# Layer norm, softmax attention, routed GELU experts, gating and output projection

A Trainium2 kernel in raw Bass, and a series of changes to it. Each change is traced through the code, then its result is given.

A first phase runs over `NG` groups of 512 tokens: it normalises, routes, projects queries, keys and values, and runs the experts, with each compute engine's work laid out in numbered slots. The attention phase then runs over `NIT` blocks of `HB` = 4 heads. PE computes 16 score products per head into three PSUM banks that are reused in the order of the list `RING`, ACT exponentiates them into `p_sb`, and PE multiplies by the values into `b6`. While one head is processed, the row maxima of the head two places ahead are computed by PE and DVE and split by Pool, and those of the next head are transposed by PE, copied by ACT and loaded by SP as extra rows of `q_st`. Named counting semaphores order everything between engines: `S` and `P` for scores and exponentials, `PV` for value products, `mTc` and `os` for the two other users of the ring banks.

## The inputs

The reference program's inputs, by name, type and shape:

~~~text
L0_attn_z: float32 [4, 1024, 128]
L0_attn_ln_w: float32 [128]
L0_attn_ln_b: float32 [128]
L0_attn_W_qkv: float32 [128, 384]
L0_attn_b_qkv: float32 [384]
L0_attn_W_proj: float32 [128, 128]
L0_attn_b_proj: float32 [128]
L0_ffn_W1: float32 [8, 128, 512]
L0_ffn_b1: float32 [8, 512]
L0_ffn_W2: float32 [8, 512, 128]
L0_ffn_b2: float32 [8, 128]
L0_ffn_Wr: float32 [128, 8]
L0_ffn_br: float32 [8]
~~~

## The kernel

This version passes the check below. Parts that the changes do not touch are left out, as marked.

~~~python
from contextlib import ExitStack
import concourse.bass as bass
from concourse import mybir
ALU = mybir.AluOpType
ACT = mybir.ActivationFunctionType
AX = mybir.AxisListType
F32 = mybir.dt.float32
F32R = mybir.dt.float32r
BF16 = mybir.dt.bfloat16
I32 = mybir.dt.int32
P = 128
TG = 512
TT = TG // P
PARTS = 3
QROWS = 96
SROWS = QROWS + PARTS
VC = 32
EPS = 1e-5
RSQRT_GUESS = 0x5F3759DF
NEWTON = 3
class Chain:
    def __init__(self, eng, sem):
        self.eng, self.sem, self.n = eng, sem, 0
    def mark(self, ins):
        self.n += 1
        ins.then_inc(self.sem, 1)
    def sync(self):
        self.eng.wait_ge(self.sem, self.n)
# ... lines 29 to 37 left out
def attention_and_experts(nc, x, ln_w, ln_b, w_qkv, b_qkv, w_proj, b_proj, w1, b1, w2, b2, w_r, b_r, out):
    B, N, D = x.shape
    E, _, HID = w1.shape
    H = 16
    DH = D // H
    SCALE = float(DH) ** -0.5
    NG = B * N // TG
    HC = HID // P
    HT = E * HC
    KT = N // P
    NT = N // P
    NHEAD = B * H
    HB = 4
    RAW = 8
    NIT = NHEAD // HB
    LAG = 6
    assert D == P and N % TG == 0 and N // TG == 2 and HID % P == 0
    x_g = x.rearrange("b (g t p) d -> (b g) p t d", p=P, t=TT)
    out_g = out.rearrange("b (g t p) d -> (b g) p t d", p=P, t=TT)
    q_dram = nc.dram_tensor("q_parts_dram", (B, D, PARTS, N), BF16, kind="Internal").ap()
    k_dram = nc.dram_tensor("k_parts_dram", (PARTS, B, D, PARTS, N), BF16, kind="Internal").ap()
    w_dram = nc.dram_tensor("expert_w_dram", (NG, TT, E, P), F32, kind="Internal").ap()
    m_dram = nc.dram_tensor("neg_max_dram", (HB, PARTS * NT, P), BF16, kind="Internal").ap()
    q_rows = q_dram.rearrange("b r i t -> (b r i) t")
    k_rows = k_dram.rearrange("j b r i t -> j (b r i) t")
    with ExitStack() as ctx:
        def sb(name, shape, dt=F32, c=ctx):
            return c.enter_context(nc.sbuf_tensor(name, shape, dt))
        def sem(name):
            return ctx.enter_context(nc.semaphore(name))
        xh = sb("xn_t_hi", [P, NG, TG], F32R)
        xl = sb("xn_t_lo", [P, NG, TG], F32R)
        ffn = sb("ffn_t", [P, NG, TG])
        v_sb = sb("v_sb", [P, B * KT, D])
        q_st = sb("q_stack", [P, HB, N], BF16)
        k_st = sb("k_stack", [P, HB, N], BF16)
# ... lines 74 to 107 left out
        rt = fs("router", [P, 6, TT, E])
        rs = fs("router_sum", [P, 2, TT])
        wT = fs("w_t", [TT * E, P])
        rows = acc[0:48, 0:P]
        nmT = wT[0:PARTS * NT, :].bitcast(BF16).rearrange("k (s p) -> k s p", s=2)
        ffn_ctx.close()
        w_raw = ffn
        att_ctx = ExitStack()
        ats = lambda name, shape, dt=F32: sb(name, shape, dt, att_ctx)
        p_sb = ats("p_ring", [P, 4, N])
        v_st = ats("v_stack", [P, HB, KT, VC])
        wp_sb = ats("wp_sb", [P, D])
        o_sb = ats("o_sb", [P, 2, TG])
        o9 = ats("o_sum", [P, 2, NT, DH + 1])
        rden = ats("rden", [P, 2, NT])
        msa = ats("msa", [P, B * NT, D])
        msaT = ats("msa_t", [P, 2, TG])
        y1 = ats("y1", [P, 2, TG])
        y2 = ats("y2", [P, 2, TG])
        x_out = ats("x_out", [P, 2, TT, D])
        att_ctx.close()
        psum = ctx.enter_context(nc.psum_tensor("psum", [P, 8 * TG], F32))
        bank = [psum[:, i * TG:(i + 1) * TG] for i in range(8)]
        wide_banks = [psum[:, (2 + 2 * i) * TG:(4 + 2 * i) * TG] for i in range(2)]
        b5, b6, b7 = bank[5], bank[6], bank[7]
        ring = [bank[0], bank[1], bank[7]]
        RING = [("P", i) for i in range(2 * KT)]
        RING.insert(RING.index(("P", 5)), ("mTc", 0))
        RING.insert(RING.index(("P", 9)), ("os", 0))
        assert len(RING) % len(ring) == 0
        def ring_bank(name, i=0):
            return ring[RING.index((name, i)) % len(ring)]
        C_B1, C_B2 = 0, HT
        C_LNW, C_LNB, C_BQ, C_BK, C_BP = (HT + E + i for i in range(5))
        NROW = HT + E + 5
        def col(i):
            return cols[:, i:i + 1]
        s = {}
        def S(name):
            if name not in s:
                s[name] = sem("s_" + name)
            return s[name]
        for name in ("const w_raw0 w_raw1 w_raw2 w_raw3 w_raw4 w_raw5 w_raw6 w_raw7 w_hi w_lo_v w_lo_p guess nwt rows ident zeros cols_t cols x xn zn t1 t2 "
                     "xnT znT xh xl lg dlt th w wt wT w_st qp_st q k v qf kf p0 r1 p1 qp vd "
                     "h hh h32 hl m2 stt acc gate dve pool "
                     "S P PV M R nmp mT mTc m_st m_ld0 m_ld1 m_ld2 m_ld3 st0 st1 st2 st3 vst oe ot os msa "
                     "wp adve apool tm tmc tp y ya yg tt ty rd tx0 tx1 out0 out1 vinit tdve").split():
            S(name)
        s_wbc = [sem(f"s_wbc{e}") for e in range(E)]
        def wait(eng, name, it, per, k):
            if isinstance(it, int):
                if it * per + k > 0:
                    eng.wait_ge(S(name), it * per + k)
            else:
                eng.wait_ge(S(name), it * per + k)
# ... lines 163 to 168 left out
        def G(t, g):
            return t[:, g, :] if isinstance(g, int) else t[:, bass.ds(g, 1), :].rearrange("p a t -> p (a t)")
        block = ctx.enter_context(nc.Block())
        def expert_phase(eng, experts, pre, first=None, extra=None):
            full = range(HT)
            def body(g, carry=True):
                plans = [(pre(g + 1), 0), (experts(g), 0)]
                if isinstance(g, int) and g == 0:
                    plans.insert(0, (first or {}, 0))
                if carry:
                    plans.insert(0, (experts(g - 1), HT))
                run_slots(full, *plans)
            body(0, carry=False)
            with eng.Fori(1, NG - 1) as g:
                body(g)
            last = NG - 1
            run_slots(full, (experts(last - 1), HT), (extra or {}, 0), (experts(last), 0))
            run_slots(range(LAG), (extra or {}, HT), (experts(last), HT))
        QP_ST = 6 * 16
# ... lines 188 to 198 left out
            def step():
                wait(sp, "t2", g, 1, 0)
                src = x_g[g] if isinstance(g, int) else x_g[bass.ds(g, 1)].rearrange("a p t d -> (a p) t d")
                sp.dma_start(xz[:, :, :], src).then_inc(S("x"), 16)
# ... lines 203 to 209 left out
            def cut(t, bb):
                return t[bb] if isinstance(bb, int) else t[bass.ds(bb, 1)].rearrange("a r i t -> (a r) i t")
            def store_q():
                wait(sp, "qp", g, 2, 1)
                sp.dma_start(cut(q_dram, b)[:, :, tok(half)], qkp[:, 0, :, :]).then_inc(S("qp_st"), 16)
# ... lines 215 to 221 left out
            def tok(hf):
                return slice(hf * TG, (hf + 1) * TG) if isinstance(hf, int) else bass.ds(hf * TG, TG)
            return [store_w], [store_q, store_k]
        def sp_wbc(sp, g, e):
            def step():
                if e == 0:
                    wait(sp, "w_st", g, 16, 16)
                wait(sp, "stt", g, E, e + 1 - E)
                src = w_dram[g, :, e, :] if isinstance(g, int) else \
                    w_dram[bass.ds(g, 1), :, e, :].rearrange("a t p -> (a t) p")
                sp.dma_start(wbc[:, e, :].rearrange("p (t c) -> p t c", t=TT), src.partition_broadcast(P))\
                    .then_inc(s_wbc[e], 16)
# ... lines 234 to 236 left out
            def rows_of(t):
                return t[r0:r0 + DH * PARTS, :] if isinstance(n, int) else t[bass.ds(r0, DH * PARTS), :]
# ... lines 239 to 242 left out
        def sp_att(sp, it, last):
            for u in range(HB):
                m = u + 1
                if not (last and m >= HB):
                    slot, mit = m % HB, it + m // HB
                    wait(sp, "mTc", mit, HB, slot + 1)
                    sp.dma_start(m_dram[slot], nmT[:, slot % 2, :]).then_inc(S("m_st"), 16)
                    wait(sp, "m_st", mit, HB * 16, (slot + 1) * 16)
                    sp.dma_start(q_st[QROWS:SROWS, slot, :],
                                 m_dram[slot].rearrange("(i t) c -> i (t c)", i=PARTS)).then_inc(S(f"m_ld{slot}"), 16)
                if not last:
                    wait(sp, "S", it, HB * 2 * KT, (u + 1) * 2 * KT)
                    sp_stage(sp, (it + 1) * HB + u, u)
        @block.sync
        def _(sp):
# ... lines 258 to 276 left out
            def store_qk(g):
                for f in sp_pre(sp, g)[1]:
                    f()
# ... lines 280 to 283 left out
            def body(g):
# ... lines 285 to 287 left out
                store_qk(g)
                if not (isinstance(g, int) and g == NG - 1):
                    sp_load_x(sp, g + 1)()
                for e in range(E):
# ... lines 292 to 299 left out
            sp.wait_ge(S("qp_st"), NG * QP_ST)
            sp.wait_ge(S("mTc"), 1)
            sp.dma_start(m_dram[0], nmT[:, 0, :]).then_inc(S("m_st"), 16)
            sp.wait_ge(S("m_st"), 16)
# ... lines 304 to 307 left out
            sp_att(sp, 0, False)
            with sp.Fori(1, NIT - 1) as it:
                sp_att(sp, it, False)
            sp_att(sp, NIT - 1, True)
            for g in range(NG):
                k = g % 2
# ... lines 314 to 327 left out
        def _(pool):
# ... lines 329 to 336 left out
                    def step():
                        wait(pool, "p0", g, 2, w + 1)
                        pool.tensor_tensor(qkf[:, w, :], qkf[:, w, :], qkp[:, w, 0, :], ALU.subtract)\
                            .then_inc(S("r1"), 1)
                    return step
                def third(w):
                    def step():
                        wait(pool, "p1", g, 2, w + 1)
                        pool.tensor_tensor(qkp[:, w, 2, :], qkf[:, w, :], qkp[:, w, 1, :], ALU.subtract)\
                            .then_inc(S("qp"), 1)
# ... lines 347 to 361 left out
                def step():
                    y, hv, a = (nwt[:, i, :] for i in (1, 2, 3))
                    wait(pool, "guess", g, 2, k)
                    for n in range(NEWTON):
                        ch.mark(pool.tensor_tensor(a, y, y, ALU.mult))
                        ch.sync()
                        ch.mark(pool.tensor_tensor(a, a, hv, ALU.mult))
                        ch.sync()
                        ch.mark(pool.tensor_scalar(a, a, 1.5, None, ALU.add))
                        if n < NEWTON - 1:
                            ch.sync()
                            ch.mark(pool.tensor_tensor(y, y, a, ALU.mult))
                            ch.sync()
                    ch.end()
                    pool.tensor_tensor(y, y, a, ALU.mult).then_inc(S("nwt"), 1)
                return step
            def experts(g):
                def add(e):
                    def step():
                        wait(pool, "stt", g, E, e + 1)
                        if e > 1:
                            wait(pool, "acc", g, E - 1, e - 1)
                        pool.tensor_tensor(acc[:, :], acc[:, :], prod[:, e % 2, :], ALU.add).then_inc(S("acc"), 1)
                    return step
                return {4 * e + 7: [add(e)] for e in range(1, E - 1)}
            run_slots(range(HT), (pre(0), 0))
            expert_phase(pool, experts, pre,
                         first={n - 3: [lambda n=n: weights_lo(pool, n)] for n in range(RAW, 2 * E)},
                         extra={17: [lambda: neg_parts(0, 0)], HT + 1: [lambda: neg_parts(0, 1)]})
            pool.wait_ge(S("m2"), NG * HT)
            pool.memset(v_st[:, :, :, DH + 1:VC], 0.0).then_inc(S("vinit"), 1)
            pool.memset(v_st[:, :, :, DH:DH + 1], 1.0).then_inc(S("vinit"), 1)
            def stage_v(it, u):
                b, h = it // (H // HB), (it % (H // HB)) * HB + u
                wait(pool, "PV", it, HB * KT // 2, (u + 1 - HB) * KT // 2)
                if isinstance(b, int):
                    src = v_sb[:, b * KT:(b + 1) * KT, h * DH:(h + 1) * DH]
                else:
                    src = v_sb[:, bass.ds(b * KT, KT), bass.ds(h * DH, DH)]
                pool.tensor_copy(v_st[:, u, :, 0:DH], src).then_inc(S("vst"), 1)
            def att(it, first, last):
                for u in range(HB):
                    if not (first and u == 0):
                        stage_v(it, u)
                    m = u + 2
                    if m < HB:
                        neg_parts(it, m)
                    elif not last:
                        neg_parts(it + 1, m - HB)
            pool.wait_ge(S("vd"), NG)
            stage_v(0, 0)
            att(0, True, False)
            with pool.Fori(1, NIT - 1) as it:
                att(it, False, False)
            att(NIT - 1, False, True)
        @block.scalar
        def _(act):
            act.wait_ge(S("cols_t"), 1)
            act.activation(cols[:, 0:NROW], b7[:, 0:NROW], ACT.Copy).then_inc(S("cols"), 1)
            def weights_hi(n):
                e, slot = n // 2, n % RAW
# ... lines 423 to 425 left out
            def pre(g):
# ... lines 427 to 431 left out
                def z_t():
                    if isinstance(g, int) and g == 0:
                        act.wait_ge(S("cols"), 1)
                    wait(act, "t2", g, 1, 1)
# ... lines 436 to 439 left out
                    def step():
                        wait(act, ("q", "k")[w], g, 1, 1)
                        wait(act, "qp", g, 2, w - 1)
                        bk, bias = ((b5, C_BQ), (b6, C_BK))[w]
                        act.activation(qkf[:, w, :], bk[:, :], ACT.Identity, bias=col(bias))\
                            .then_inc(S(("qf", "kf")[w]), 1)
# ... lines 446 to 449 left out
                def w_t():
                    wait(act, "wt", g, 1, 1)
                    wait(act, "w_st", g, 16, 0)
                    act.activation(wT[:, :], b7[0:TT * E, 0:P], ACT.Copy).then_inc(S("wT"), 1)
                return {9: [x_t], 15: [tanh], 18: [z_t], 21: [qk(0)], 22: [qk(1)], 24: [w_t]}
            def experts(g):
                def gelu(i):
                    def step():
                        wait(act, "h", g, HT, i + 1)
                        wait(act, "m2", g, HT, i - 3)
                        e, c = i // HC, i % HC
                        act.activation(hh[:, i % 4, :], bank[i % 2][:, :], ACT.Gelu, bias=col(C_B1 + i))\
                            .then_inc(S("hh"), 1)
                        wait(act, "hl", g, HT, i - 1)
                        act.activation(h32[:, i % 2, :], bank[i % 2][:, :], ACT.Gelu, bias=col(C_B1 + i))\
                            .then_inc(S("h32"), 1)
                    return step
                return {i: [gelu(i)] for i in range(HT)}
            def neg_max_t(it, u, early=False):
                m_tr = (b7 if early else ring_bank("mTc"))[0:PARTS * NT, 0:P // 2].bitcast(BF16)
                wait(act, "mT", it, HB, u + 1)
                wait(act, "m_st", it, HB * 16, (u - 1) * 16)
                act.activation(nmT[:, u % 2, :], m_tr, ACT.Copy).then_inc(S("mTc"), 1)
            def hi(ns):
                return [lambda n=n: weights_hi(n) for n in ns]
            run_slots(range(HT), (pre(0), 0), ({9: hi(range(2)), 12: hi(range(2, RAW))}, 0))
            expert_phase(act, experts, pre, first={n - RAW: hi([n]) for n in range(RAW, 2 * E)},
                         extra={20: [lambda: (wait(act, "w_st", NG, 16, 0), neg_max_t(0, 0, early=True))]})
            def o_copy(it, u):
                wait(act, "PV", it, HB * KT // 2, (u + 1) * KT // 2)
                wait(act, "ot", it, HB, u - 1)
                act.activation(o_sb[:, u % 2, :], b6[:, :], ACT.Copy).then_inc(S("oe"), 1)
            def att(it, first, last):
                for u in range(HB):
                    for i in range(2 * KT):
                        kt, a = i // 2, i % 2
                        wait(act, "S", it, HB * 2 * KT, u * 2 * KT + i + 1)
                        if i % 4 == 0:
                            wait(act, "PV", it, HB * KT // 2, u * KT // 2 + kt // 2 - 1)
                        act.activation(p_sb[:, kt % 4, a * TG:(a + 1) * TG], ring_bank("P", i)[:, :], ACT.Exp,
                                       scale=SCALE).then_inc(S("P"), 1)
                        if i == 3:
                            if u:
                                o_copy(it, u - 1)
                            elif not first:
                                o_copy(it - 1, HB - 1)
                        if i == 4:
                            if u + 1 < HB:
                                neg_max_t(it, u + 1)
                            elif not last:
                                neg_max_t(it + 1, 0)
            att(0, True, False)
            with act.Fori(1, NIT - 1) as it:
                att(it, False, False)
            att(NIT - 1, False, True)
            o_copy(NIT - 1, HB - 1)
            for g in range(NG):
                k = g % 2
                act.activation(ffn[:, g, :], ffn[:, g, :], ACT.Silu).then_inc(S("gate"), 1)
                wait(act, "tm", 0, 0, g + 1)
                wait(act, "tp", 0, 0, g - 1)
                act.activation(msaT[:, k, :], bank[k][:, :], ACT.Copy).then_inc(S("tmc"), 1)
        @block.tensor
        def _(pe):
            pe.wait_ge(S("ident"), 2)
            pe.wait_ge(S("rows"), 6 * 16)
            pe.transpose(b7[:, 0:NROW], rows[0:NROW, :], ident[0:NROW, 0:NROW]).then_inc(S("cols_t"), 1)
            pe.wait_ge(S("const"), 4 * 16)
            def pre(g):
                def t1():
# ... lines 520 to 530 left out
                def logits():
                    wait(pe, "xnT", g, 1, 1)
                    if isinstance(g, int) and g == 0:
                        pe.wait_ge(S("cols"), 1)
                    wait(pe, "vd", g, 1, 0)
                    for t in range(TT):
                        m = pe.matmul(b7[:, t * E:(t + 1) * E], xnT[:, t * P:(t + 1) * P], wr_sb[:, :],
                                      start=True, stop=True)
                    m.then_inc(S("lg"), 1)
                def qk():
                    wait(pe, "znT", g, 1, 1)
                    pe.matmul(b5[:, :], wqkv_sb[:, 0:D], znT[:, :], start=True, stop=True).then_inc(S("q"), 1)
                    pe.matmul(b6[:, :], wqkv_sb[:, D:2 * D], znT[:, :], start=True, stop=True).then_inc(S("k"), 1)
                def w_t():
                    wait(pe, "w", g, 1, 1)
                    pe.transpose(b7[0:TT * E, 0:P], rt[:, 5, :, :].rearrange("p t e -> p (t e)"), ident[:, :])\
                        .then_inc(S("wt"), 1)
                def v():
                    wait(pe, "wT", g, 1, 1)
                    for t in range(TT):
                        m = pe.matmul(b7[:, t * P:(t + 1) * P], znT[:, t * P:(t + 1) * P], wqkv_sb[:, 2 * D:3 * D],
                                      start=True, stop=True)
                    m.then_inc(S("v"), 1)
                return {8: [t1], 11: [logits], 17: [t2], 20: [qk], 22: [w_t], 26: [v]}
            def experts(g):
                def up(i):
                    def step():
                        if i == 0:
                            wait(pe, "xl", g, 1, 1)
                        if isinstance(g, int) and g == 0 and i % HC == 0:
                            n = 2 * (i // HC) + 2
                            pe.wait_ge(S("w_lo_v" if n <= RAW else "w_lo_p"), n if n <= RAW else n - RAW)
                        wait(pe, "h32", g, HT, i - 1)
                        e, c = i // HC, i % HC
                        o = bank[i % 2][:, :]
                        ws = slice(c * P, (c + 1) * P)
                        pe.matmul(o, w1h[:, e, ws], G(xh, g), start=True, stop=False)
                        pe.matmul(o, w1l[:, e, ws], G(xh, g), start=False, stop=False)
                        pe.matmul(o, w1h[:, e, ws], G(xl, g), start=False, stop=True).then_inc(S("h"), 1)
                    return step
                def down(i):
                    def step():
                        e, c = i // HC, i % HC
                        if c == 0:
                            wait(pe, "stt", g, E, e - 1)
                        o = bank[2 + e % 2][:, :]
                        ws = slice(c * D, (c + 1) * D)
                        wait(pe, "hh", g, HT, i + 1)
                        pe.matmul(o, w2h[:, e, ws], hh[:, i % 4, :], start=(c == 0), stop=False)
                        pe.matmul(o, w2l[:, e, ws], hh[:, i % 4, :], start=False, stop=False)
                        wait(pe, "hl", g, HT, i + 1)
                        pe.matmul(o, w2h[:, e, ws], hl[:, i % 4, :], start=False, stop=(c == HC - 1))\
                            .then_inc(S("m2"), 1)
                    return step
                plan = {i: [up(i)] for i in range(HT)}
                for i in range(HT):
                    plan.setdefault(i + 2, []).append(down(i))
                return plan
            def max_scores(it, u, t, early=False):
                if t == 0:
                    wait(pe, f"st{u}", it, 96, 96)
                wait(pe, "R", it, HB * NT, u * NT + t - (not early))
                first = 4 if early else 2 + 2 * (t % 2)
                for c in range(2):
                    m = pe.matmul(bank[first + c][:, :], q_st[0:QROWS, u, t * P:(t + 1) * P],
                                  k_st[0:QROWS, u, c * TG:(c + 1) * TG], start=True, stop=True)
                m.then_inc(S("M"), 1)
            def ring_free(it, u, what):
                at = RING.index(what) - len(ring)
                n = it * HB + u if isinstance(it, int) else None
                if n is not None:
                    skipped = {("os", 0)} if n == 0 else {("mTc", 0)} if n == NHEAD - 1 else ()
                    while at >= 0 and RING[at] in skipped:
                        at -= len(ring)
                name, i = RING[at]
                u -= at < 0
                if name == "P":
                    wait(pe, "P", it, HB * 2 * KT, u * 2 * KT + i + 1)
                elif name == "mTc":
                    wait(pe, "mTc", it, HB, u + 2)
                else:
                    wait(pe, "os", it, HB, u)
            def m_t(it, u, early=False):
                wait(pe, "nmp", it, HB, u + 1)
                if not early:
                    ring_free(it, u - 1, ("mTc", 0))
                m_tr = (b7 if early else ring_bank("mTc"))[0:PARTS * NT, 0:P // 2].bitcast(BF16)
                pe.transpose(m_tr, nmp[:, u, :, :].rearrange("p i t -> p (i t)"), ident_b[:, :])\
                    .then_inc(S("mT"), 1)
            def early(u, t):
                return lambda: max_scores(0, u, t, early=True)
            beside = {2 * n + 1: [early(n // NT, n % NT)] for n in range(2 * NT)}
            beside[19].append(lambda: m_t(0, 0, early=True))
            run_slots(range(HT), (pre(0), 0))
            expert_phase(pe, experts, pre, extra=beside)
            def scores(it, u, i):
                kt, a = i // 2, i % 2
                ring_free(it, u, ("P", i))
                pe.matmul(ring_bank("P", i)[:, :], k_st[0:SROWS, u, kt * P:(kt + 1) * P],
                          q_st[0:SROWS, u, a * TG:(a + 1) * TG], start=True, stop=True).then_inc(S("S"), 1)
            def pv(it, u, m):
                if m == 0:
                    wait(pe, "vst", it, HB, u + 1)
                    wait(pe, "oe", it, HB, u)
                wait(pe, "P", it, HB * 2 * KT, u * 2 * KT + 4 * m + 4)
                for g4 in range(4):
                    kt, a = 2 * m + g4 // 2, g4 % 2
                    mm = pe.matmul(b6[VC * g4:VC * (g4 + 1), :], v_st[:, u, kt, :],
                                   p_sb[:, kt % 4, a * TG:(a + 1) * TG],
                                   start=(m == 0), stop=(m == KT // 2 - 1), skip_group_check=True)
                mm.then_inc(S("PV"), 1)
            def o_t(it, u, final=False):
                wait(pe, "oe", it, HB, u + 1)
                if final:
                    wait(pe, "P", it, HB * 2 * KT, HB * 2 * KT)
                else:
                    ring_free(it, u + 1, ("os", 0))
                for j in range(TT):
                    m = pe.transpose(ring_bank("os")[:, j * P:(j + 1) * P], o_sb[:, u % 2, j * P:(j + 1) * P], ident[:, :])
                m.then_inc(S("ot"), 1)
            def att(it, first, last):
                for u in range(HB):
                    prev = (it, u - 1) if u else (it - 1, HB - 1)
                    has_prev = not (first and u == 0)
                    wait(pe, f"m_ld{u}", it, 16, 16)
                    for j in range(KT // 2):
                        def heads_max(t):
                            if u + 2 < HB:
                                max_scores(it, u + 2, t)
                            elif not last:
                                max_scores(it + 1, u + 2 - HB, t)
                        scores(it, u, 4 * j)
                        heads_max(2 * j)
                        if j == 1:
                            if u + 1 < HB:
                                m_t(it, u + 1)
                            elif not last:
                                m_t(it + 1, 0)
                        if j == 2 and has_prev:
                            o_t(*prev)
                        scores(it, u, 4 * j + 1)
                        if j:
                            pv(it, u, j - 1)
                        elif has_prev:
                            pv(*prev, KT // 2 - 1)
                        scores(it, u, 4 * j + 2)
                        heads_max(2 * j + 1)
                        scores(it, u, 4 * j + 3)
            pe.wait_ge(S("stt"), NG * E)
            pe.wait_ge(S("h32"), NG * HT)
            pe.wait_ge(S("kf"), NG)
            pe.wait_ge(S("vd"), NG)
            pe.wait_ge(S("R"), 2 * NT)
            pe.wait_ge(S("mTc"), 1)
            att(0, True, False)
            with pe.Fori(1, NIT - 1) as it:
                att(it, False, False)
            att(NIT - 1, False, True)
            pv(NIT - 1, HB - 1, KT // 2 - 1)
            o_t(NIT - 1, HB - 1, final=True)
            def msa_turn(g):
                wait(pe, "tmc", 0, 0, g - 1)
                for t in range(TT):
                    m = pe.transpose(bank[g % 2][:, t * P:(t + 1) * P], msa[:, g * TT + t, :], ident[:, :])
                m.then_inc(S("tm"), 1)
            def project(g):
                if g == 0:
                    pe.wait_ge(S("wp"), 16)
                wait(pe, "tmc", 0, 0, g + 1)
                wait(pe, "y", 0, 0, g - 1)
                pe.matmul(bank[2 + g % 2][:, :], wp_sb[:, :], msaT[:, g % 2, :], start=True, stop=True)\
                    .then_inc(S("tp"), 1)
            def y_turn(g):
                wait(pe, "yg", 0, 0, g + 1)
                wait(pe, "ty", 0, 0, g - 1)
                for t in range(TT):
                    m = pe.transpose(bank[4 + g % 2][:, t * P:(t + 1) * P], y2[:, g % 2, t * P:(t + 1) * P],
                                     ident[:, :])
                m.then_inc(S("tt"), 1)
            pe.wait_ge(S("msa"), NHEAD)
            for g in range(NG + 2):
                if g < NG:
                    msa_turn(g)
# ... lines 714 to 718 left out
        def _(dve):
# ... lines 720 to 724 left out
            def guess_rsqrt(k):
                def step():
                    v, y, hv = (nwt[:, i, :] for i in range(3))
                    ch.mark(dve.tensor_scalar(v, mv[:, :, 1], EPS, None, ALU.add))
                    ch.sync()
                    ch.mark(dve.tensor_scalar(guess[:, :], v.bitcast(I32), 1, None, ALU.logical_shift_right))
                    ch.mark(dve.tensor_scalar(hv, v, -0.5, None, ALU.mult))
                    ch.sync()
                    dve.tensor_scalar(y.bitcast(I32), guess[:, :], -1.0, float(RSQRT_GUESS), ALU.mult, ALU.add)\
                        .then_inc(S("guess"), 1)
                return step
            def spread(t0, t1):
                def step():
                    for t in range(t0, t1):
                        i = dve.bn_stats(st1[:, t, :], xz[:, t, :])
                    ch.mark(i)
                return step
# ... lines 742 to 747 left out
            def pre(g):
                def x_here():
                    wait(dve, "x", g, 16, 16)
                def z_here():
                    wait(dve, "xn", g, 1, 1)
                def normalise(done):
                    def step():
                        wait(dve, "nwt", g, 2, 1 if done == "xn" else 2)
                        if done == "zn":
                            wait(dve, "t1", g, 1, 1)
                        for t in range(TT):
                            i = dve.tensor_scalar(xz[:, t, :], xz[:, t, :], mv[:, t, 0:1], nwt[:, 1, t:t + 1],
                                                  ALU.subtract, ALU.mult)
                        i.then_inc(S(done), 1)
                    return step
                def high_x():
                    wait(dve, "xnT", g, 1, 1)
                    dve.tensor_copy(G(xh, g), xnT[:, :]).then_inc(S("xh"), 1)
# ... lines 766 to 769 left out
                def router_top():
                    wait(dve, "lg", g, 1, 1)
                    ch.mark(dve.tensor_tensor(lg[:, :, :], b7[:, 0:TT * E].rearrange("p (t e) -> p t e", e=E),
                                              br_bc[:, :].unsqueeze(1).broadcast_to([P, TT, E]), ALU.add))
                    ch.sync()
# ... lines 775 to 780 left out
                    ch.mark(dve.tensor_tensor(rt[:, 2, :, :], lg[:, :, :], top[:, :, 1:2].broadcast_to([P, TT, E]),
                                              ALU.is_ge))
                def router_weights():
                    wait(dve, "th", g, 1, 1)
                    ch.mark(dve.tensor_scalar(rt[:, 3, :, :], rt[:, 1, :, :], 1.0, None, ALU.add))
# ... lines 786 to 789 left out
                    ch.mark(dve.tensor_tensor(rt[:, 3, :, :], rt[:, 3, :, :], rt[:, 4, :, :], ALU.mult))
                def router_sum():
                    ch.sync()
                    ch.mark(dve.tensor_tensor(rt[:, 3, :, :], rt[:, 3, :, :], rt[:, 2, :, :], ALU.mult))
# ... lines 794 to 796 left out
                    ch.mark(dve.reciprocal(rs[:, 1, :], rs[:, 0, :]))
                def router_done():
                    ch.end()
                    wait(dve, "wt", g, 1, 0)
                    dve.tensor_tensor(rt[:, 5, :, :], rt[:, 3, :, :],
                                      rs[:, 1, :].unsqueeze(2).broadcast_to([P, TT, E]), ALU.mult)\
                        .then_inc(S("w"), 1)
                def first(w):
                    def step():
                        wait(dve, ("qf", "kf")[w], g, 1, 1)
                        wait(dve, "qp_st", g, QP_ST, 0)
                        dve.tensor_copy(qkp[:, w, 0, :], qkf[:, w, :]).then_inc(S("p0"), 1)
                    return step
                def second(w):
                    def step():
                        wait(dve, "r1", g, 2, w + 1)
                        dve.tensor_copy(qkp[:, w, 1, :], qkf[:, w, :]).then_inc(S("p1"), 1)
                    return step
                def values():
                    wait(dve, "v", g, 1, 1)
                    dst = v_sb[:, g * TT:(g + 1) * TT, :] if isinstance(g, int) else v_sb[:, bass.ds(g * TT, TT), :]
                    dve.tensor_tensor(dst, b7[:, :].rearrange("p (t d) -> p t d", d=D),
                                      bv_bc[:, :].unsqueeze(1).broadcast_to([P, TT, D]), ALU.add)\
                        .then_inc(S("vd"), 1)
                return {0: [x_here, spread(0, 2)], 1: [spread(2, 4)], 2: [moments], 3: [guess_rsqrt(1)],
                        7: [normalise("xn")], 8: [z_here, spread(0, 2)], 9: [spread(2, 4)], 10: [moments],
                        11: [guess_rsqrt(2), high_x], 12: [low_x], 14: [router_top], 15: [normalise("zn")],
                        17: [router_weights], 18: [router_sum], 19: [router_done],
                        22: [first(0)], 23: [first(1)], 26: [second(0)], 27: [second(1)], 29: [values]}
            def experts(g):
                def low_h(i):
                    def step():
                        wait(dve, "h32", g, HT, i + 1)
                        wait(dve, "m2", g, HT, i - 3)
                        dve.tensor_tensor(hl[:, i % 4, :], h32[:, i % 2, :], hh[:, i % 4, :].bitcast(F32),
                                          ALU.subtract).then_inc(S("hl"), 1)
                    return step
                def combine(e):
                    def step():
                        wait(dve, "m2", g, HT, (e + 1) * HC)
                        if isinstance(g, int):
                            dve.wait_ge(s_wbc[e], 16 * (g + 1))
                        else:
                            dve.wait_ge(s_wbc[e], 16 * g + 16)
                        if e == 0:
                            wait(dve, "acc", g, E - 1, 0)
                        if e > 2:
                            wait(dve, "acc", g, E - 1, e - 2)
                        dst = prod[:, e % 2, :] if e else acc[:, :]
                        dve.scalar_tensor_tensor(dst, bank[2 + e % 2][:, :], col(C_B2 + e), wbc[:, e, :],
                                                 ALU.add, ALU.mult).then_inc(S("stt"), 1)
                    return step
                def total():
                    wait(dve, "stt", g, E, E)
                    wait(dve, "acc", g, E - 1, E - 2)
                    dve.tensor_tensor(G(ffn, g), acc[:, :], prod[:, (E - 1) % 2, :], ALU.add).then_inc(S("acc"), 1)
                plan = {4 * e + 6: [combine(e)] for e in range(E)}
                plan[4 * E + 4] = [total]
                for i in range(HT):
                    plan.setdefault(i, []).append(low_h(i))
                return plan
            def row_max(it, u, t, early=False):
                wait(dve, "M", it, HB * NT, u * NT + t + 1)
                pair = psum[:, 4 * TG:6 * TG] if early else wide_banks[t % 2]
                dve.tensor_reduce(mx[:, u, t:t + 1], pair, AX.X, ALU.max, negate=True).then_inc(S("R"), 1)
            def lo(ns):
                return [lambda n=n: weights_lo(dve, n) for n in ns]
            def early(u, t):
                return lambda: row_max(0, u, t, early=True)
            run_slots(range(HT), (pre(0), 0), ({12: lo(range(2)), 14: lo([2]), 17: lo([3]), 21: lo(range(4, RAW))}, 0))
            expert_phase(dve, experts, pre, extra={2 * n + 2: [early(n // NT, n % NT)] for n in range(2 * NT)})
            def head_out(it, u):
                wait(dve, "ot", it, HB, u + 1)
                turned = ring_bank("os")[:, :].rearrange("p (j k a r) -> p a j r k", k=2, a=2, r=VC)
                for a in range(2):
                    i = dve.tensor_reduce(o9[:, u % 2, a * TT:(a + 1) * TT, :], turned[:, a, :, 0:DH + 1, :],
                                          AX.X, ALU.add)
                i.then_inc(S("os"), 1)
                wait(dve, "os", it, HB, u + 1)
                dve.reciprocal(rden[:, u % 2, :], o9[:, u % 2, :, DH]).then_inc(S("rd"), 1)
                wait(dve, "rd", it, HB, u + 1)
                b, h = it // (H // HB), (it % (H // HB)) * HB + u
                dst = msa[:, b * NT:(b + 1) * NT, h * DH:(h + 1) * DH] if isinstance(it, int) else \
                    msa[:, bass.ds(b * NT, NT), bass.ds(h * DH, DH)]
                dve.tensor_tensor(dst, o9[:, u % 2, :, 0:DH], rden[:, u % 2, :].unsqueeze(2)
                                  .broadcast_to([P, NT, DH]), ALU.mult).then_inc(S("msa"), 1)
            def att(it, first, last):
                for u in range(HB):
                    for t in range(NT):
                        m = u + 2
                        if m < HB:
                            row_max(it, m, t)
                        elif not last:
                            row_max(it + 1, m - HB, t)
                        if t == 4 and not (first and u == 0):
                            head_out(*((it, u - 1) if u else (it - 1, HB - 1)))
            att(0, True, False)
            with dve.Fori(1, NIT - 1) as it:
                att(it, False, False)
            att(NIT - 1, False, True)
            head_out(NIT - 1, HB - 1)
            def gated(g):
                k = g % 2
                wait(dve, "tp", 0, 0, g + 1)
                dve.scalar_tensor_tensor(y1[:, k, :], bank[2 + k][:, :], col(C_BP), xh[:, g, :].bitcast(F32),
                                         ALU.add, ALU.add).then_inc(S("y"), 1)
                wait(dve, "y", 0, 0, g + 1)
                wait(dve, "tt", 0, 0, g - 1)
                dve.tensor_tensor(y2[:, k, :], y1[:, k, :], xl[:, g, :].bitcast(F32), ALU.add).then_inc(S("ya"), 1)
                wait(dve, "ya", 0, 0, g + 1)
                wait(dve, "gate", 0, 0, g + 1)
                dve.tensor_tensor(y2[:, k, :], y2[:, k, :], ffn[:, g, :], ALU.mult).then_inc(S("yg"), 1)
            def finish(g):
                k = g % 2
                wait(dve, "tt", 0, 0, g + 1)
                wait(dve, f"tx{k}", 0, 0, 16 * (g // 2 + 1))
                dst = x_out[:, k, :, :]
                dve.tensor_tensor(dst, bank[4 + k][:, :].rearrange("p (t d) -> p t d", d=D), dst, ALU.add)\
# ... lines 915 to 920 left out
_INS = ["L0_attn_z", "L0_attn_ln_w", "L0_attn_ln_b", "L0_attn_W_qkv", "L0_attn_b_qkv", "L0_attn_W_proj",
        "L0_attn_b_proj", "L0_ffn_W1", "L0_ffn_b1", "L0_ffn_W2", "L0_ffn_b2", "L0_ffn_Wr", "L0_ffn_br"]
def kernel(**inputs):
# ... lines 924 to 929 left out
    for name in _INS:
        a = _np.ascontiguousarray(inputs[name])
        arrays[f"in_{name}_dram"] = a
        args.append(nc.dram_tensor(f"in_{name}_dram", a.shape, _mybir.dt.from_np(a.dtype), kind="ExternalInput").ap())
    shape = inputs["L0_attn_z"].shape
    args.append(nc.dram_tensor("out_0_dram", shape, _mybir.dt.float32, kind="ExternalOutput").ap())
# ... lines 936 to 939 left out
~~~

## The check

Each version is built for the chip and then run in the instruction-level simulator with its race detector on. The run must end, and the outputs must be finite and agree with the reference within bounds. A version can fail by a data race (a PSUM bank conflict among them), a semaphore race, a deadlock, NaN or inf, wrong values, a read of memory that it has not written, or a refusal by the build. The simulator fills memory that was never written with NaN and refuses most reads of bytes that still belong to an earlier tile.

## Change 1, to the kernel above

~~~diff
--- before.py
+++ after.py
@@ -132,8 +132,8 @@
         b5, b6, b7 = bank[5], bank[6], bank[7]
         ring = [bank[0], bank[1], bank[7]]
         RING = [("P", i) for i in range(2 * KT)]
-        RING.insert(RING.index(("P", 5)), ("mTc", 0))
-        RING.insert(RING.index(("P", 9)), ("os", 0))
+        RING.insert(RING.index(("P", 6)), ("mTc", 0))
+        RING.insert(RING.index(("P", 10)), ("os", 0))
         assert len(RING) % len(ring) == 0
         def ring_bank(name, i=0):
             return ring[RING.index((name, i)) % len(ring)]
@@ -488,12 +488,12 @@
                             wait(act, "PV", it, HB * KT // 2, u * KT // 2 + kt // 2 - 1)
                         act.activation(p_sb[:, kt % 4, a * TG:(a + 1) * TG], ring_bank("P", i)[:, :], ACT.Exp,
                                        scale=SCALE).then_inc(S("P"), 1)
-                        if i == 3:
+                        if i == 2:
                             if u:
                                 o_copy(it, u - 1)
                             elif not first:
                                 o_copy(it - 1, HB - 1)
-                        if i == 4:
+                        if i == 5:
                             if u + 1 < HB:
                                 neg_max_t(it, u + 1)
                             elif not last:
@@ -661,6 +661,11 @@
                                 max_scores(it + 1, u + 2 - HB, t)
                         scores(it, u, 4 * j)
                         heads_max(2 * j)
+                        scores(it, u, 4 * j + 1)
+                        if j:
+                            pv(it, u, j - 1)
+                        elif has_prev:
+                            pv(*prev, KT // 2 - 1)
                         if j == 1:
                             if u + 1 < HB:
                                 m_t(it, u + 1)
@@ -668,11 +673,6 @@
                                 m_t(it + 1, 0)
                         if j == 2 and has_prev:
                             o_t(*prev)
-                        scores(it, u, 4 * j + 1)
-                        if j:
-                            pv(it, u, j - 1)
-                        elif has_prev:
-                            pv(*prev, KT // 2 - 1)
                         scores(it, u, 4 * j + 2)
                         heads_max(2 * j + 1)
                         scores(it, u, 4 * j + 3)
@@ -681,7 +681,6 @@
             pe.wait_ge(S("kf"), NG)
             pe.wait_ge(S("vd"), NG)
             pe.wait_ge(S("R"), 2 * NT)
-            pe.wait_ge(S("mTc"), 1)
             att(0, True, False)
             with pe.Fori(1, NIT - 1) as it:
                 att(it, False, False)
@@ -888,7 +887,7 @@
                             row_max(it, m, t)
                         elif not last:
                             row_max(it + 1, m - HB, t)
-                        if t == 4 and not (first and u == 0):
+                        if t == 5 and not (first and u == 0):
                             head_out(*((it, u - 1) if u else (it - 1, HB - 1)))
             att(0, True, False)
             with dve.Fori(1, NIT - 1) as it:
~~~

The change moves `mTc` and `os` one place later in `RING`, shifts the matching PE, ACT and DVE steps, and drops PE's `mTc` wait before `att`. Two things are to be checked: whether PE's issue order and every `ring_free` wait follow the new `RING`, and whether the early `neg_max_t` read of `b7` is ordered before `scores` overwrites it.

`RING` now reads products 0 to 5, `mTc`, 6 to 9, `os`, 10 to 15: `mTc` is index 6, `bank[0]`, and `os` index 11, `b7`. PE issues 4, 5, `pv`, `m_t`, 6 and 8, 9, `pv`, `o_t`, 10, the same order. Three places back, `m_t` waits on exponential 3, product 8 on `mTc`, `o_t` on exponential 7, product 12 on `os`; head 0 skips `os`, the last head skips `mTc`. ACT's `o_copy` after exponential 2 needs the previous head's fourth `pv`, issued after product 1. Its `neg_max_t` after exponential 5 needs `m_t`, whose preceding `pv` needs exponentials 0 to 3. DVE's `row_max` 5 needs `heads_max(5)`, issued before product 12 waits on `os`. No circle forms.

The early `neg_max_t` reads `b7` and raises `mTc` to 1. PE's first write of `b7` in `att` is product 2, behind `wait(pe, f"m_ld{u}", it, 16, 16)`. Slot 0's extra rows come from `m_dram[0]`, which SP stores only after `sp.wait_ge(S("mTc"), 1)`. The read therefore precedes every score of head 0.

Verdict: it passes the check.

Result: the version passed the check.

## Change 2, on top of change 1

~~~diff
--- before.py
+++ after.py
@@ -681,12 +681,13 @@
             pe.wait_ge(S("kf"), NG)
             pe.wait_ge(S("vd"), NG)
             pe.wait_ge(S("R"), 2 * NT)
+            pe.wait_ge(S("mTc"), 1)
             att(0, True, False)
             with pe.Fori(1, NIT - 1) as it:
                 att(it, False, False)
             att(NIT - 1, False, True)
             pv(NIT - 1, HB - 1, KT // 2 - 1)
-            o_t(NIT - 1, HB - 1, final=True)
+            o_t(NIT - 1, HB - 1)
             def msa_turn(g):
                 wait(pe, "tmc", 0, 0, g - 1)
                 for t in range(TT):
~~~

The change adds a PE wait for `mTc` to reach 1 before `att` and calls the last `o_t` without `final=True`. Two things are to be checked: whether the early `neg_max_t` can raise `mTc` without any PE work issued after the new wait, and whether `P` reaches the count that `ring_free` requests in that last `o_t`.

PE's `m_t(0, 0, early=True)` stands in `beside[19]`, inside `expert_phase`, ahead of the new wait. ACT's `neg_max_t(0, 0, early=True)` asks `mT` for 1 and `m_st` for -16, which `wait` drops, after a wait on `w_st`, counted by SP. Nothing behind the new wait is needed, so `mTc` reaches 1 and this place holds.

The last `o_t` has `it` = `NIT - 1` and `u` = 3, and now calls `ring_free(it, u + 1, ("os", 0))`. `os` is index 11; index 8 is ("P", 7), and n = `NHEAD` skips nothing. The wait asks `P` for (NIT - 1) * 64 + 4 * 16 + 8 = NIT * 64 + 8. ACT raises `P` once per `Exp`: 16 per head, 64 per block, NIT * 64 in all. There is no head `NHEAD`, so the count stays 8 short.

PE parks before these transposes and never reaches `msa_turn(0)`, leaving `tm` at 0. ACT, past its last `Exp` and `o_copy`, parks on `tm` for 1. DVE's last `head_out` waits for an `ot` that never comes. No engine can move.

Verdict: it deadlocks.

Result: the version deadlocked.

~~~text
DeadlockException: Deadlock detected!
simulate(): machine quiescent with 39 timeline(s) still parked — deadlock:
  core 0 I-2383: parked on SemWait { wait: SyncWait { sync_type: semaphore, id: 181, ant_name: Some("s_tm"), wait_mode: sem_ge_imm, wait_value: Some(1), wait_reg: None }, receive_overhead_ns: 8 }
  core 0 I-2384: parked on DeviceAcquire { device: Engine { engine: Activation, component: WAIT_STAGE }, role: OTHER, parts: DeviceParts { mask: 65535, mode: 0 } }
  core 0 I-2386: parked on DeviceAcquire { device: Engine { engine: Activation, component: WAIT_STAGE }, role: OTHER, parts: DeviceParts { mask: 65535, mode: 0 } }
  core 0 I-2387: parked on DeviceAcquire { device: Engine { engine: Activation, component: WAIT_STAGE }, role: OTHER, parts: DeviceParts { mask: 65535, mode: 0 } }
[cut]
~~~

## Change 3, on top of change 1

~~~diff
--- before.py
+++ after.py
@@ -681,6 +681,7 @@
             pe.wait_ge(S("kf"), NG)
             pe.wait_ge(S("vd"), NG)
             pe.wait_ge(S("R"), 2 * NT)
+            pe.wait_ge(S("mTc"), 1)
             att(0, True, False)
             with pe.Fori(1, NIT - 1) as it:
                 att(it, False, False)
~~~

The change adds a PE wait for `mTc` to reach 1 just before the first `att` call. Two things are to be checked: whether ACT reaches the early `neg_max_t` increment of `mTc` without needing PE work issued after this wait, and whether `scores` first writes `b7` only after that `neg_max_t` has read the early transpose.

The new wait is the last of PE's list before `att(0, True, False)`. ACT's early `neg_max_t` asks `mT` for 1, `m_st` for -16, which `wait` drops, and follows a wait on `w_st`, counted by SP. `mT` comes from `m_t(0, 0, early=True)` in `beside[19]`, and the eight early `max_scores` of head 0 stand in slots 1 to 15 of the same plan. All of this PE work is issued inside `expert_phase`, ahead of the wait, and Pool's `neg_parts(0, 0)` is in its own `extra`. ACT therefore raises `mTc` to 1 with PE standing at the wait.

The early transpose and its ACT read use `b7`. Every other `neg_max_t` is issued in ACT's `att`, behind the early one, so a count of 1 marks precisely this read. In PE's `att` the ring gives products 0 and 1 `bank[0]` and `bank[1]`; product 2, `RING` index 2, is the first to write `b7`. It is issued after the wait, so the read has completed before `scores` overwrites the bank.

Verdict: it passes the check.

Result: the version passed the check.

## Change 4, on top of change 3

~~~diff
--- before.py
+++ after.py
@@ -888,7 +888,7 @@
                             row_max(it, m, t)
                         elif not last:
                             row_max(it + 1, m - HB, t)
-                        if t == 5 and not (first and u == 0):
+                        if t == 4 and not (first and u == 0):
                             head_out(*((it, u - 1) if u else (it - 1, HB - 1)))
             att(0, True, False)
             with dve.Fori(1, NIT - 1) as it:
~~~

The change moves DVE's `head_out` call in `att` from after the `t == 5` `row_max` to after the `t == 4` one. Two things are to be checked: whether PE can reach `o_t` and raise `ot` without an `R` increment that DVE issues after `head_out`, and whether `os` is raised before `scores` reuses the `ring_bank("os")` bank.

In a head's loop PE issues `heads_max(4)` after product 8, then product 9, `pv`, `o_t`, product 10 and `heads_max(5)`. `max_scores` for row `t` waits for `t - 1` of that head's `R` counts, so `heads_max(4)` needs 3. DVE issues `row_max` 0 to 4, five counts, before `head_out`, and `row_max` 4 needs the `M` of `heads_max(4)`, which precedes `o_t`. `o_t` itself waits on `oe`, raised by ACT's `o_copy` after exponential 2, and on exponential 7 through `ring_free`. No later `R` stands between PE and `ot`, so `head_out` is released. `heads_max(5)` then needs 4 counts, also already issued.

`os` is `RING` index 11, `b7`. Index 14, product 12, is the next user, and its `ring_free` waits for `os` at `it * HB + u`, the number of heads before this one. `head_out` attaches that increment to its second `tensor_reduce` of the bank. It now does so without needing row 5, and product 12 follows it. In head 0, where no `head_out` runs, the `os` entry is skipped and exponential 7 guards the bank.

Verdict: it passes the check.

Result: the version passed the check.
